# A change to a kernel

A Trainium2 kernel in Tile for eight cores. Each change is traced through the code before it is run; then its result is given, and at the end why.

## The inputs

From the reference program:

~~~python
kernel_name = 'mk_adaln_ffn_d1_seqx_r4_bf0c65'
~~~

The reference program's inputs, by name, type and shape, before any split over the cores:

~~~text
x: bfloat16 [32, 64, 1024]
cond_128: bfloat16 [32, 128]
fside_S_0: bfloat16 [64]
L0_cond_weight: bfloat16 [64, 16, 9]
L0_cond_c_weight: bfloat16 [64, 128]
L0_ffn_A_w: bfloat16 [512, 1024]
L0_ffn_B_w: bfloat16 [1024, 512]
L0_ffn_Wq_w: bfloat16 [16, 1024]
L0_ffn_keys: bfloat16 [64, 16]
~~~

## The kernel

This version passes the check below.

~~~python
import concourse.bass as bass
import concourse.tile as tile
from concourse import mybir
from concourse.libnrt import PhysicalAddress, logical_to_physical_core_id
from concourse.kernels.custom_comms.operand import get_peer_info
from concourse.masks import make_identity
BF = mybir.dt.bfloat16
F16 = mybir.dt.float16
F32 = mybir.dt.float32
I32 = mybir.dt.int32
ALU = mybir.AluOpType
ACTF = mybir.ActivationFunctionType
ET = mybir.EngineType
R = 8
NB = 4
L = 1024
HS = 2.0 ** -6
MS = 2.0 ** 8
XW = L + 8
NP = 4
N_WARM = 5
def input_shard_spec():
    ranks = ("core_a", "core_b", "hbm")
    return {"x": (ranks, None, None), "cond_128": (ranks, None), "L0_ffn_B_w": (ranks, None)}
def kernel(tc, ins, outs):
    nc = tc.nc
    x, cond, bias = ins["x"], ins["cond_128"], ins["fside_S_0"]
    cw, ccw = ins["L0_cond_weight"], ins["L0_cond_c_weight"]
    A, B = ins["L0_ffn_A_w"], ins["L0_ffn_B_w"]
    Wq, keys = ins["L0_ffn_Wq_w"], ins["L0_ffn_keys"]
    out = outs[0]
    with (
        tc.sbuf_pool(name="consts", bufs=1) as cp,
        tc.sbuf_pool(name="work", bufs=2) as wp,
        tc.psum_pool(name="ps", bufs=1) as pp,
        tc.manual_schedule(engines={ET.PE, ET.SP, ET.Activation, ET.DVE}),
    ):
        xc = [cp.tile([128, 2, XW], BF, name=f"xc{i}") for i in range(2)]
        w_sb = cp.tile([64, 144], BF, name="w_sb")
        a_d = [cp.tile([128, 4, 256], BF, name=f"a_d{r}") for r in range(2)]
        Ad = A[:, :].rearrange("(a i r) (k f) -> k r i a f", i=32, r=4, k=4)
        a_sb = cp.tile([128, 2, 1024], BF, name="a_sb")
        Av = A[:, :].rearrange("(p rr) d -> p rr d", rr=4)
        nc.sync.dma_start(w_sb[:], cw[:, :, :].rearrange("o c k -> o (c k)"))
        for xt in xc:
            nc.vector.memset(xt[:, :, 0:4], 0.0)
            nc.vector.memset(xt[:, :, L + 3:XW], 0.0)
        ones = cp.tile([128, 128], BF, name="ones")
        nc.vector.memset(ones[:], 1.0)
        dummy = cp.tile([128, 512], BF, name="dummy")
        nc.vector.memset(dummy[:], 0.0)
        tiny = cp.tile([1, 1], F32, name="tiny")
        nc.scalar.activation(tiny[:], ones[0:1, 0:1], ACTF.Exp)
        xv = x[:, :, :].rearrange("n c l -> c n l")
        def load_x(n0, t):
            nc.sync.dma_start(xc[n0 // 2][t:128:2, :, 4 - t:4 - t + L], xv[:, n0:n0 + 2, :])
        b_sb = cp.tile([128, 64], BF, name="b_sb")
        nc.vector.memset(b_sb[:], 0.0)
        cc_sb = cp.tile([68, 128], BF, name="cc_sb")
        keys_sb = cp.tile([64, 16], BF, name="keys_sb")
        wq_sb = cp.tile([16, 1024], BF, name="wq_sb")
        bw_sb = cp.tile([128, 512], BF, name="bw_sb")
        xr = cp.tile([128, 2, 1024], BF, name="xr")
        xrv = x[:, :, :].rearrange("(t n) c l -> (n c) t l", t=2)
        load_x(0, 0)
        load_x(0, 1)
        nc.sync.dma_start(cc_sb[0:64, :], ccw[:, :])
        nc.sync.dma_start(keys_sb[:], keys[:, :])
        nc.sync.dma_start(bw_sb[:], B[:, :])
        nc.sync.dma_start(a_sb[:, 0, :], Av[:, 2, :])
        nc.sync.dma_start(a_sb[:, 1, :], Av[:, 3, :])
        def load_d(r):
            for k in range(4):
                nc.sync.dma_start(a_d[r][32 * k:32 * k + 32], Ad[k, r])
        load_d(0)
        load_d(1)
        load_x(2, 0)
        load_x(2, 1)
        nc.sync.dma_start(xr[:, 0, :], xrv[:, 0, :])
        ident = cp.tile([128, 128], BF, name="ident")
        make_identity(nc, ident[:])
        nc.gpsimd.dma_start(cc_sb[64:68, :], cond[:, :])
        nc.gpsimd.dma_start(b_sb[0:1, :], bias[:].unsqueeze(0))
        nc.gpsimd.dma_start(wq_sb[:], Wq[:, :])
        w4 = cp.tile([64, 10, 16, 2], BF, name="w4")
        nc.vector.memset(w4[:, 0, :, 0], 0.0)
        nc.vector.memset(w4[:, 9, :, 1], 0.0)
        wv = w_sb[:].rearrange("o (c k) -> o k c", k=9)
        nc.vector.tensor_scalar_mul(w4[:, 1:10, :, 0], wv, HS)
        nc.vector.tensor_scalar_mul(w4[:, 0:9, :, 1], wv, HS)
        def warm(k, nm, tag):
            t = pp.tile([128, 512], F32, name=nm, tag=tag)
            for i in range(k):
                nc.tensor.matmul(t[:], lhsT=dummy[:, 0:128], rhs=dummy[:], start=True, stop=True)
        ht = cp.tile([128, 8, NB * 64], F16, name="ht")
        cb = cp.tile([128, 64], F16, name="cb")
        def conv_tiles():
            return [pp.tile([128, 2, 8, 16], F32, name=f"cv{g}", tag=f"C{g}") for g in range(4)]
        def conv(ps, n0, n, first=False):
            for i, s in enumerate([2, 4, 0, 6, -2, 8, -4, 10]):
                q0, q1 = max(0, 2 - s), min(7, 11 - s)
                for g in range(4):
                    r = slice(g * 32, (g + 1) * 32)
                    nc.tensor.matmul(
                        ps[g][:, n, q0:q1 + 1, :].rearrange("m q o -> m (q o)"),
                        lhsT=xc[n0 // 2][r, n, s + 4:s + 5 + 8 * 127:8],
                        rhs=vr[r, s - 2 + q0:s - 1 + q1, :],
                        start=(first and i == 0), stop=False, skip_group_check=True,
                        tile_position=(g * 32, 0),
                    )
        def conv_bias(ps, n0, n, first):
            for g in range(4):
                r = slice(g * 32, (g + 1) * 32)
                k = g * 32 + n0 + n
                nc.tensor.matmul(
                    ps[g][:, n], lhsT=ident[r, k:k + 1].to_broadcast([32, 128]),
                    rhs=cb[r, g * 16:(g + 1) * 16].unsqueeze(1).to_broadcast([32, 8, 16]),
                    start=first, stop=True, skip_group_check=True, tile_position=(g * 32, 0),
                )
        def conv_evac(ps, n0, g, eng):
            dst = ht[:, :, n0 * 64:(n0 + 2) * 64].rearrange("m q (n o) -> m n q o", n=2)
            eng(dst[:, :, :, g * 16:(g + 1) * 16], ps[g][:])
        atp = [cp.tile([128, 8, 128], BF, name=f"atp{r}") for r in range(2)]
        atd = [[cp.tile([128, 128, 2], BF, name=f"atd{r}{u}") for u in range(4)] for r in range(2)]
        bt = cp.tile([128, R, 4, 128], BF, name="bt")
        bm = cp.tile([128, 4, 128], BF, name="bm")
        a32 = [a[:].rearrange("p a f -> p (a f)").bitcast(I32).rearrange(
            "p (b m u) -> p u b m", b=4, u=4) for a in a_d]
        def tr_d(r, u):
            nc.vector.transpose(
                atd[r][u][:].rearrange("m j e -> m (j e)").bitcast(I32), a32[r][:, u])
        bv = bw_sb[:].rearrange("o (j r) -> o r j", r=4)
        av = a_sb[:].rearrange("j r (m p) -> j r p m", p=8)
        def tr_a(r, tag):
            tp = pp.tile([128, 8, 128], BF, name="tp", tag=tag)
            for q in range(8):
                nc.tensor.transpose(tp[:, q, :], av[:, r, 7 - q, :], ident[:])
            return tp
        def ev_a(r, tp, eng):
            eng(atp[r][:], tp[:])
        def tr_b():
            tp = pp.tile([128, 4, 128], BF, name="tpb", tag="T0")
            for r in range(4):
                nc.tensor.transpose(tp[:, r, :], bv[:, r, :], ident[:])
            return tp
        act, dve = nc.scalar.copy, nc.vector.tensor_copy
        zg = cp.tile([128, 4, NB * 64], BF, name="zg")
        y = cp.tile([128, 2, NP, 256], BF, name="y")
        ybuf = cp.tile([128, R - 1, 2, NP, 256], BF, name="ybuf")
        def scores(t):
            tok = slice(t * 128, (t + 1) * 128)
            sc = pp.tile([128, 64], F32, name="sc", tag="G")
            for q in range(8):
                nc.tensor.matmul(sc[:], lhsT=ht[:, q, tok], rhs=mt[:, q, :],
                                 start=(q == 0), stop=(q == 7))
            return sc
        class Router:
            def __init__(self, sc, fill=lambda: None):
                self.sc = sc
                self.m1 = wp.tile([128, 8], F32, name="m1")
                nc.vector.max(self.m1[:], sc[:])
                fill()
                self.nm = wp.tile([128, 1], F32, name="nm")
                self.s1 = wp.tile([128, 64], F32, name="s1")
                nc.vector.tensor_scalar_mul(self.nm[:], self.m1[:, 0:1], -1.0 / (HS * MS))
                nc.vector.match_replace(self.s1[:], self.m1[:], sc[:], -3.0e38)
            def exp(self):
                self.e1 = wp.tile([128, 64], F32, name="e1")
                nc.scalar.activation(self.e1[:], self.sc[:], ACTF.Exp, bias=self.nm[:],
                                     scale=1.0 / (HS * MS))
            def top(self, fill=lambda: None):
                self.m2 = wp.tile([128, 8], F32, name="m2")
                nc.vector.max(self.m2[:], self.s1[:])
                fill()
                self.s2 = wp.tile([128, 64], F32, name="s2")
                nc.vector.match_replace(self.s2[:], self.m2[:], self.s1[:], -3.0e38)
            def gates(self):
                self.g = wp.tile([128, 64, 2], BF, name="g")
                self.gs = wp.tile([128, 1], F32, name="gs")
                nc.vector.scalar_tensor_tensor(
                    out=self.g[:], in0=self.s2[:].unsqueeze(2).to_broadcast([128, 64, 2]),
                    scalar=-3.0e38, in1=self.e1[:].unsqueeze(2).to_broadcast([128, 64, 2]),
                    op0=ALU.is_le, op1=ALU.mult, accum_out=self.gs[:],
                )
            def recip(self):
                self.rs = wp.tile([128, 1], F32, name="rs")
                nc.vector.reciprocal(self.rs[:], self.gs[:])
        def z_tiles(tags):
            return [pp.tile([128, k, 128], F32, name=f"zp{i}", tag=tag)
                    for i, (tag, k) in enumerate(zip(tags, (2, 1, 1)))]
        def ffn_p(t, z, r):
            for q in range(8):
                nc.tensor.matmul(z[0][:, r, :], lhsT=atp[r][:, q, :],
                                 rhs=ht[:, q, t * 128:(t + 1) * 128],
                                 start=(q == 0), stop=(q == 7))
        def ffn_d(t, z, r, us=range(4)):
            for u in us:
                for e in range(2):
                    nc.tensor.matmul(
                        z[1 + r][:, 0, :], lhsT=atd[r][u][:, :, e],
                        rhs=ht[:, 7 - 2 * u - e, t * 128:(t + 1) * 128],
                        start=(u == 0 and e == 0), stop=(u == 3 and e == 1),
                    )
        def expand(r, tag, eng=nc.scalar.mul):
            gp = pp.tile([128, 128], F32, name="gp", tag=tag)
            nc.tensor.matmul(gp[:], lhsT=r.g[:].rearrange("k e r -> k (e r)"), rhs=ident[:],
                             start=True, stop=True)
            r.gs2 = wp.tile([128, 128], F32, name="gs2")
            eng(r.gs2[:], gp[:], 4.0 / HS)
        def gating(t, z, r, i):
            tok = slice(t * 128, (t + 1) * 128)
            r0, k = [(2, 2), (0, 1), (1, 1)][i]
            nc.vector.tensor_tensor(
                out=zg[:, r0:r0 + k, tok], in0=z[i][:],
                in1=r.gs2[:].unsqueeze(1).to_broadcast([128, k, 128]), op=ALU.mult,
            )
        def ffn_out(t, h, tag):
            tok = slice(t * 128, (t + 1) * 128)
            op = pp.tile([128, 256], F32, name="op", tag=tag)
            for nb in (2, 3, 0, 1):
                nc.tensor.matmul(
                    op[:], lhsT=zg[:, nb, tok],
                    rhs=bt[:, 2 * h:2 * h + 2, nb, :],
                    start=(nb == 2), stop=(nb == 1),
                )
            return op
        def y_evac(t, h, op, r):
            nc.vector.scalar_tensor_tensor(
                out=y[:, t, h, :], in0=op[:], scalar=r.rs[:],
                in1=xr[:, t, h * 256:(h + 1) * 256], op0=ALU.mult, op1=ALU.add,
            )
        warm(N_WARM, "warm0", "G")
        vr = cp.tile([128, 10, 16], BF, name="vr")
        vps = pp.tile([128, 10, 16], F32, name="vps", tag="T1")
        for j in range(10):
            for g in range(4):
                nc.tensor.matmul(
                    vps[g * 32:(g + 1) * 32, j, :],
                    lhsT=w4[:, j].rearrange("o c t -> o (c t)"),
                    rhs=ident[0:64, g * 16:(g + 1) * 16], start=True, stop=True,
                    skip_group_check=True, tile_position=(0, g * 32),
                )
        nc.vector.tensor_copy(vr[:], vps[:])
        ctp = pp.tile([128, 128], BF, name="ctp", tag="Z")
        warm(2, "warm1", "G")
        nc.tensor.transpose(ctp[:, 0:68], cc_sb[:], ident[0:68, 0:68])
        ct = cp.tile([128, 64], BF, name="ct")
        cd = cp.tile([128, 4, 32], BF, name="cd")
        nc.vector.memset(cd[:], 0.0)
        nc.vector.tensor_copy(cd[:, :, 0:NB], ctp[:, 64:68].unsqueeze(1).to_broadcast([128, 4, NB]))
        nc.scalar.copy(ct[:], ctp[:, 0:64])
        ktp = pp.tile([128, 128], BF, name="ktp", tag="G")
        nc.tensor.transpose(ktp[0:16, 0:64], keys_sb[:], ident[0:64, 0:64])
        kt = cp.tile([16, 64], BF, name="kt")
        nc.scalar.mul(kt[:], ktp[0:16, 0:64], MS)
        cv = conv_tiles()
        conv(cv, 0, 0, True)
        cbp = pp.tile([128, 64], F32, name="cbp", tag="Z")
        nc.tensor.matmul(cbp[:], lhsT=cd[:].rearrange("k g n -> k (g n)"), rhs=ct[:],
                         start=True, stop=False)
        nc.tensor.matmul(cbp[:], lhsT=ones[:], rhs=b_sb[:], start=False, stop=True)
        nc.scalar.mul(cb[:], cbp[:], HS)
        b_tp = tr_b()
        nc.scalar.copy(bm[:], b_tp[:])
        with tc.collective(replica_groups=[list(range(R))], shared_outs=[bt[:]], sems=1,
                           stream="weights") as bc:
            (recv,) = bc.sems
            inc = bc.remote_dma_broadcast_einops(
                bt[:].rearrange("j r q o -> j r (q o)"), bm[:].rearrange("j q o -> j (q o)"),
                remote_sem=recv, repeat="R p f -> S p R f")
            bc.wait_inc(recv, inc, acquire=[bt[:]])
        conv(cv, 0, 1)
        for n in range(2):
            conv_bias(cv, 0, n, False)
        conv_evac(cv, 0, 0, act)
        for g in range(1, 4):
            conv_evac(cv, 0, g, dve)
        mtp = pp.tile([128, 8, 64], F32, name="mtp", tag="G")
        wqv = wq_sb[:].rearrange("r (m p) -> r p m", p=8)
        for q in range(8):
            nc.tensor.matmul(mtp[:, q, :], lhsT=wqv[:, 7 - q, :], rhs=kt[:], start=True, stop=True)
        mt = cp.tile([128, 8, 64], F16, name="mt")
        nc.scalar.copy(mt[:], mtp[:])
        a0 = tr_a(0, "T0")
        a1 = tr_a(1, "T1")
        ev_a(0, a0, act)
        ev_a(1, a1, act)
        sc = scores(0)
        for u in range(3):
            tr_d(0, u)
        z = z_tiles(["Z", "C1", "G"])
        ffn_d(0, z, 0, (0, 1, 2))
        r0 = Router(sc, lambda: tr_d(0, 3))
        r0.exp()
        r0.top(lambda: tr_d(1, 0))
        tr_d(1, 1)
        r0.gates()
        tr_d(1, 2)
        tr_d(1, 3)
        r0.recip()
        ffn_p(0, z, 0)
        ffn_d(0, z, 0, (3,))
        ffn_p(0, z, 1)
        expand(r0, "C0")
        ffn_d(0, z, 1)
        for i in range(3):
            gating(0, z, r0, i)
        op = ffn_out(0, 0, "T0")
        y_evac(0, 0, op, r0)
        nc.vector.memset(xr[0:1, 1, 0:1], 0.0)
        nc.sync.dma_start(xr[:, 1, :], xrv[:, 1, :])
        op = ffn_out(0, 1, "T1")
        y_evac(0, 1, op, r0)
        cv = conv_tiles()
        for n in range(2):
            conv_bias(cv, 2, n, n == 0)
            conv(cv, 2, n)
        conv_evac(cv, 2, 0, act)
        conv_evac(cv, 2, 2, dve)
        conv_evac(cv, 2, 1, act)
        conv_evac(cv, 2, 3, dve)
        op = ffn_out(0, 2, "T0")
        y_evac(0, 2, op, r0)
        op = ffn_out(0, 3, "T1")
        r1 = Router(scores(1))
        y_evac(0, 3, op, r0)
        r1.exp()
        r1.top()
        r1.gates()
        r1.recip()
        z = z_tiles(["C0", "C1", "C2"])
        ffn_p(1, z, 0)
        ffn_p(1, z, 1)
        ffn_d(1, z, 0)
        expand(r1, "C3")
        ffn_d(1, z, 1)
        for i in range(3):
            gating(1, z, r1, i)
        for h in range(NP):
            op = ffn_out(1, h, ["Z", "T0", "T1", "G"][h])
            y_evac(1, h, op, r1)
        with tc.collective(
            replica_groups=[list(range(R))], shared_outs=[ybuf[:]], sems=4 * NP
        ) as cc:
            ov = out[:, :, :].rearrange(
                "(r t n) c (h l) -> t h (n c) r l", r=R, t=2, h=NP)
            for arm in tc.SwitchCoreId([ET.Pool, ET.SP], n=128):
                rank = arm.logical % R
                base = arm.logical - rank
                pas = [
                    PhysicalAddress.from_phys(
                        logical_to_physical_core_id(base + r, arm.node_id_4, trn_type="TRN2"),
                        node_id=arm.node_id_4)
                    for r in range(R)
                ]
                peers = [get_peer_info(pas[r], pas[0]) for r in range(R)]
                near = [r for r in range(1, R) if peers[r].peer_dma_mask == 0xFFFF]
                far = [r for r in range(1, R) if peers[r].peer_dma_mask != 0xFFFF]
                pieces = [(t, h) for t in range(2) for h in range(NP)]
                if rank:
                    peer = peers[rank]
                    for i, (t, h) in enumerate(pieces):
                        cc.remote_dma(
                            ybuf[:, rank - 1, t, h, :], y[:, t, h, :],
                            remote_sem=cc.sems[2 * i + (rank in far)],
                            pid=peer.peer_pid, routing_id=peer.peer_routing_id,
                            dma_engine_mask=peer.peer_dma_mask,
                        )
                else:
                    cc.wait_entry_barrier(synchronizes=[ybuf[:]])
                    def own(i):
                        t, h = pieces[i]
                        k = 2
                        nc.sync.dma_start(ov[t, h:h + k, :, 0, :].rearrange("h p l -> p h l"),
                                          y[:, t, h:h + k, :])
                    def theirs(i, k, grp):
                        t, h = pieces[i]
                        total = sum(bin(peers[r].peer_dma_mask).count("1") for r in grp)
                        cc.wait_inc(cc.sems[2 * i + k], total,
                                    acquire=[ybuf[:, r - 1, t, h, :] for r in grp])
                        lo = 0
                        for j in range(1, len(grp) + 1):
                            if j == len(grp) or grp[j] != grp[j - 1] + 1:
                                a, b = grp[lo], grp[j - 1] + 1
                                nc.sync.dma_start(ov[t, h, :, a:b, :], ybuf[:, a - 1:b - 1, t, h, :])
                                lo = j
                    for step in ("o0 o2 n0 f0 n1 f1 n2 f2 n3 f3 o4 n4 f4 n5 f5 "
                                 "n6 f6 o6 n7 f7").split():
                        i = int(step[1])
                        if step[0] == "o":
                            own(i)
                        elif step[0] == "n":
                            theirs(i, 0, near)
                        else:
                            theirs(i, 1, far)
~~~

## The check

Each version is built for the chip and then run in the instruction-level simulator with its race detector on. The run must end, and the outputs must be finite and agree with the reference within bounds. A version can fail by a data race, a semaphore race, a deadlock, NaN or inf, wrong values, a read of memory that it has not written, or a refusal by the build. The simulator fills memory that was never written with NaN and refuses most reads of bytes that still belong to an earlier tile. Tile gives a tile its slot at its first write; tiles of one tag take their slots in the order in which the code first writes them, while other ready work may be reordered; a deadlock over slots is found when the kernel is built.

## Change 1, to the kernel above

~~~diff
--- before.py
+++ after.py
@@ -21,7 +21,7 @@
 N_WARM = 5
 def input_shard_spec():
     ranks = ("core_a", "core_b", "hbm")
-    return {"x": (ranks, None, None), "cond_128": (ranks, None), "L0_ffn_B_w": (ranks, None)}
+    return {"x": (ranks, None, None), "cond_128": (ranks, None)}
 def kernel(tc, ins, outs):
     nc = tc.nc
     x, cond, bias = ins["x"], ins["cond_128"], ins["fside_S_0"]
@@ -66,22 +66,23 @@
         load_x(0, 1)
         nc.sync.dma_start(cc_sb[0:64, :], ccw[:, :])
         nc.sync.dma_start(keys_sb[:], keys[:, :])
-        nc.sync.dma_start(bw_sb[:], B[:, :])
         nc.sync.dma_start(a_sb[:, 0, :], Av[:, 2, :])
-        nc.sync.dma_start(a_sb[:, 1, :], Av[:, 3, :])
-        def load_d(r):
-            for k in range(4):
-                nc.sync.dma_start(a_d[r][32 * k:32 * k + 32], Ad[k, r])
-        load_d(0)
-        load_d(1)
+        for k in range(8):
+            if k == 2:
+                nc.sync.dma_start(a_sb[:, 1, :], Av[:, 3, :])
+            nc.sync.dma_start(a_d[k // 4][32 * (k % 4):32 * (k % 4) + 32], Ad[k % 4, k // 4])
+        nc.sync.dma_start(xr[:, 0, 0:512], xrv[:, 0, 0:512])
         load_x(2, 0)
         load_x(2, 1)
-        nc.sync.dma_start(xr[:, 0, :], xrv[:, 0, :])
+        nc.sync.dma_start(xr[:, 0, 512:], xrv[:, 0, 512:])
         ident = cp.tile([128, 128], BF, name="ident")
         make_identity(nc, ident[:])
         nc.gpsimd.dma_start(cc_sb[64:68, :], cond[:, :])
         nc.gpsimd.dma_start(b_sb[0:1, :], bias[:].unsqueeze(0))
         nc.gpsimd.dma_start(wq_sb[:], Wq[:, :])
+        pid = nc.gpsimd.partition_id()
+        nc.gpsimd.dma_start(
+            bw_sb[:], B[:, :].rearrange("(p r) n -> p (r n)", r=R)[:, bass.ds(pid * 512, 512)])
         w4 = cp.tile([64, 10, 16, 2], BF, name="w4")
         nc.vector.memset(w4[:, 0, :, 0], 0.0)
         nc.vector.memset(w4[:, 9, :, 1], 0.0)
@@ -122,8 +123,8 @@
             eng(dst[:, :, :, g * 16:(g + 1) * 16], ps[g][:])
         atp = [cp.tile([128, 8, 128], BF, name=f"atp{r}") for r in range(2)]
         atd = [[cp.tile([128, 128, 2], BF, name=f"atd{r}{u}") for u in range(4)] for r in range(2)]
-        bt = cp.tile([128, R, 4, 128], BF, name="bt")
-        bm = cp.tile([128, 4, 128], BF, name="bm")
+        bt = [cp.tile([128, R, 4, 2, 32], BF, name=f"bt{t}") for t in range(2)]
+        bm = [cp.tile([128, 4, 64], BF, name=f"bm{t}") for t in range(2)]
         a32 = [a[:].rearrange("p a f -> p (a f)").bitcast(I32).rearrange(
             "p (b m u) -> p u b m", b=4, u=4) for a in a_d]
         def tr_d(r, u):
@@ -220,7 +221,7 @@
             for nb in (2, 3, 0, 1):
                 nc.tensor.matmul(
                     op[:], lhsT=zg[:, nb, tok],
-                    rhs=bt[:, 2 * h:2 * h + 2, nb, :],
+                    rhs=bt[h // 2][:, :, nb, h % 2, :].rearrange('j r i -> j i r'),
                     start=(nb == 2), stop=(nb == 1),
                 )
             return op
@@ -260,15 +261,6 @@
                          start=True, stop=False)
         nc.tensor.matmul(cbp[:], lhsT=ones[:], rhs=b_sb[:], start=False, stop=True)
         nc.scalar.mul(cb[:], cbp[:], HS)
-        b_tp = tr_b()
-        nc.scalar.copy(bm[:], b_tp[:])
-        with tc.collective(replica_groups=[list(range(R))], shared_outs=[bt[:]], sems=1,
-                           stream="weights") as bc:
-            (recv,) = bc.sems
-            inc = bc.remote_dma_broadcast_einops(
-                bt[:].rearrange("j r q o -> j r (q o)"), bm[:].rearrange("j q o -> j (q o)"),
-                remote_sem=recv, repeat="R p f -> S p R f")
-            bc.wait_inc(recv, inc, acquire=[bt[:]])
         conv(cv, 0, 1)
         for n in range(2):
             conv_bias(cv, 0, n, False)
@@ -281,7 +273,19 @@
             nc.tensor.matmul(mtp[:, q, :], lhsT=wqv[:, 7 - q, :], rhs=kt[:], start=True, stop=True)
         mt = cp.tile([128, 8, 64], F16, name="mt")
         nc.scalar.copy(mt[:], mtp[:])
-        a0 = tr_a(0, "T0")
+        b_tp = tr_b()
+        def share_b(t):
+            nc.scalar.copy(bm[t][:], b_tp[:, :, 64 * t:64 * t + 64])
+            with tc.collective(replica_groups=[list(range(R))], shared_outs=[bt[t][:]], sems=1,
+                               stream=f"weights{t}") as bc:
+                (recv,) = bc.sems
+                inc = bc.remote_dma_broadcast_einops(
+                    bt[t][:].rearrange("j r q h i -> j r (q h i)"),
+                    bm[t][:].rearrange("j q o -> j (q o)"),
+                    remote_sem=recv, repeat="R p f -> S p R f")
+                bc.wait_inc(recv, inc, acquire=[bt[t][:]])
+        share_b(0)
+        a0 = tr_a(0, "Z")
         a1 = tr_a(1, "T1")
         ev_a(0, a0, act)
         ev_a(1, a1, act)
@@ -298,6 +302,7 @@
         tr_d(1, 2)
         tr_d(1, 3)
         r0.recip()
+        share_b(1)
         ffn_p(0, z, 0)
         ffn_d(0, z, 0, (3,))
         ffn_p(0, z, 1)
~~~

### Trace

1. The hunks, in order.
 - The input spec drops `L0_ffn_B_w`, so each core receives the whole of B.
 - The SP loads: `bw_sb` leaves the list, the `a_d` loop is flattened with `a_sb[:, 1]` at k == 2, and the `xr[:, 0]` load splits at column 512.
 - Pool gains `partition_id()` and a load of `bw_sb` at a run-time column.
 - `bt` and `bm` become lists of two: `[128, 8, 4, 2, 32]` and `[128, 4, 64]`.
 - `ffn_out` takes a new strided rhs.
 - The old broadcast block goes. `tr_b` (T0) moves behind `mt`, `share_b(0)` follows it, and `tr_a(0)` goes from T0 to Z.
 - `share_b(1)` comes after `r0.recip()`. The streams are `weights0` and `weights1`, one semaphore each.

2. B's shape. The old `bw_sb[:] <- B[:, :]` filled [128, 512] from a shard over 8 ranks, so the whole is [1024, 512]. `"(p r) n -> p (r n)", r=R` gives p = 128 and a row of 4096. The strides are 512 for r and 1 for n, which merge into one run. The slice starts at `pid * 512`: core 0 takes 0..511, core 3 takes 1536..2047, core 7 takes 3584..4095, which ends exactly at 4096. Partition p therefore holds B row 8p + pid, and the shape is [128, 512] on both sides.

3. Does `pid` equal the slot that the broadcast uses? The replica group is `list(range(R))`, so group position and core number coincide for cores 0..7, and the last collective uses `arm.logical % R` in the same way. How `partition_id()` gets its value is not in the printed lines. With eight cores, 0..7 is the natural range, and nothing printed contradicts it.

4. Do the new rows end in the right columns? `tr_b` gives tp[j, q, o] = bw[o, 4j + q] = B[8o + pid, 4j + q]. `bm[t]` takes o = 64t..64t+63, so its shape [128, 4, 64] matches the source slice. The broadcast writes `bt[t]` as "j r (q h i)", 4·2·32 = 256, from "j (q o)", 4·64 = 256, so o' = 32h + i. Hence bt[t][j, R, q, h', i] = B[8(64t + 32h' + i) + R, 4j + q], whose row is 512t + 256h' + 8i + R.
 - h = 0: t 0, h' 0, rows 0..255.
 - h = 1: t 0, h' 1, rows 256..511.
 - h = 3: t 1, h' 1, rows 768..1023.

 `'j r i -> j i r'` makes column 8i + R, in ascending row order. This equals the old order, where `bt[:, 2h:2h+2, nb, :]` gave rows 256h..256h+255. The values agree.

5. Is that rhs legal? Its partition is j in dim 0. The free dims are i (32, step 1) and r (8, step 4·2·32 = 256 elements), all inside one row of 2048 elements. It has 256 columns against `op[128, 256]`, 1 KiB of one bank. The Trainium skill's SBUF page says that partitions come from dim 0 alone and later dims step along the partition; both later dims do so, and 7·256 + 3·64 + 32 + 31 = 2047 stays within the row.

6. The flattened loads. k = 0 gives a_d[0][0:32] from Ad[0, 0]; k = 3 gives a_d[0][96:128] from Ad[3, 0]; k = 4 gives a_d[1][0:32] from Ad[0, 1]; k = 7 gives a_d[1][96:128] from Ad[3, 1]. These are the pairs that `load_d(0)` and `load_d(1)` made. The `xr` halves 0:512 and 512:1024 cover the row, before `y_evac(0, h)` reads columns 256h..256h+255. All eight pieces and both halves have a writer.

7. PE's read of `bw_sb` now depends on a Pool DMA. Pool runs `make_identity`, three small loads, then this one, none of which needs a PE result. `tr_b` reads the same tile name, so the tracked dependency holds it until the load completes. The DMA does not transpose, so the Pool queue may issue it.

8. PSUM tags with one slot each. T0: `b_tp` is now its first tile, read by ACT in `share_b(0)` and again in `share_b(1)`. The next T0 tile is `ffn_out(0, 0, "T0")`. Could it take the bank before the second read? The copy in `share_b(1)` reads `b_tp`, so that copy is an accessor that the release must follow. The reverse question, a cycle: ACT's copy of `bm[1]` needs only `b_tp`, finished long before, and follows `r0.exp()`, which needs `sc` and `nm`, neither of which needs T0. PE reaches `ffn_out` afterwards, so no wait closes a ring.

9. Z: `ctp`, `cbp`, then the new `tp` (8·128·2 = 2048 bytes, exactly one bank), then zp0. `tp` waits for `nc.scalar.mul(cb[:], cbp[:], HS)`, issued earlier on ACT. zp0 is first written by `ffn_p(0, z, 0)`, after `ev_a(0, a0, act)`. `ffn_d(0, z, 0, (0, 1, 2))` writes z[1] in C1, released by the conv evacuations, so it does not touch Z. T1 keeps vps, then `a1`. First writes agree with code order.

10. Bank conflicts: while ACT copies `bm[0]` from T0, PE writes Z and T1. While ACT copies `bm[1]`, PE may write Z and C1. Each live tile has its own bank. A bf16 read of PSUM by ACT at column 64, byte 128 of each 256-byte run, is element aligned.

11. The removed block took its `wait_inc(recv, inc, acquire=[bt[:]])` with it. Each `share_b(t)` brings its own, with its own semaphore and `acquire=[bt[t][:]]`. `ffn_out(0, 0)` and `(0, 1)` read bt[0]; h = 2 and 3 read bt[1], after both calls in the code. Can one increment satisfy the other wait? `recv` comes from a separate collective with `sems=1` in a separate stream, so the counts do not mix by the printed lines. The entry barriers inside the collectives are not printed.

12. Cross-core waiting: a core's send t needs its own `bm[t]`. Even if one engine does send 0, wait 0, send 1, wait 1 in order, every wait 0 needs only sends 0, and each send 0 precedes any wait. `bm[1]` comes from ACT through `r0.exp()`, which needs no `bt`. The order terminates on eight cores. No `bt[t]` byte is written or read locally before its broadcast.

13. Space: two `bt` of 4096 bytes replace one of 8192, and two `bm` of 512 replace one of 1024, so there is no growth. No use of the old `bt[:]` or `load_d` remains.

14. Weighing: no fault emerged. The riskiest new access is the Pool load at `pid * 512`, closed by the row of 4096 with pid in 0..7; next is the long-lived `b_tp`, closed by the release, which must follow the copy in `share_b(1)`. What stays open is the builder's handling of the run-time slice and of the two extra streams. The forecast is a pass.

Verdict before the run: it passes the check (chance of passing: 79 in 100).

### Result

The version passed the check.

## Why change 1 passed

A near version read memory that it had not written, or went out of bounds:

~~~text
concourse.bass_interp.WorkerFailure: Worker process crashed during simulation: 1 (exit code 1), 2 (exit code 1), 3 (exit code 1), 4 (exit code 1), 5 (exit code 1), 6 (exit code 1), 7 (exit code 1), 8 (exit code 1)
Worker 1 raised ValueError: bw_sb_127: access pattern [[16384, 4], [1, 16384]] at element offset 0, with 2-byte elements, spans bytes [0, 32768) of each partition, counted from the tensor's first byte there, but the tensor's bytes there are [0, 1024). On trn2 a run past the end does not wrap into the next partition: it lands on whatever is allocated after the tensor in the same one. Keep the access inside the tensor, or allocate one tensor that covers the whole range
[cut]
~~~

From that version to this one:

~~~diff
--- before.py
+++ after.py
@@ -83,7 +83,5 @@
         pid = nc.gpsimd.partition_id()
         nc.gpsimd.dma_start(
-            bw_sb[:].rearrange("(h i) n -> h i n", h=NP),
-            B[:, :].rearrange("(h r i) n -> h r i n", r=R, i=32)[:, bass.ds(pid, 1), :, :]
-            .rearrange("h r i n -> h (r i) n"))
+            bw_sb[:], B[:, :].rearrange("(p r) n -> p (r n)", r=R)[:, bass.ds(pid * 512, 512)])
         w4 = cp.tile([64, 10, 16, 2], BF, name="w4")
         nc.vector.memset(w4[:, 0, :, 0], 0.0)
@@ -224,5 +222,5 @@
                 nc.tensor.matmul(
                     op[:], lhsT=zg[:, nb, tok],
-                    rhs=bt[h // 2][:, :, nb, h % 2, :],
+                    rhs=bt[h // 2][:, :, nb, h % 2, :].rearrange('j r i -> j i r'),
                     start=(nb == 2), stop=(nb == 1),
                 )
~~~

The easiest place to break is the new Pool load into `bw_sb`, because the spec no longer shards B and each core must pick its own 128 rows. The passing line writes plain `bw_sb[:]`: partition in dim 0, 512 bf16 elements, 1024 bytes. The source row is 8·512 = 4096 elements, and `bass.ds(pid * 512, 512)` ends at 4096 for pid 7.

The near version viewed the destination as `bw_sb[:].rearrange("(h i) n -> h i n", h=NP)`. Dim 0 then has four steps of 32·512 = 16384 elements, and i and n merge into one run of 16384 elements, 32768 bytes, inside a partition where the tensor has only 1024 bytes. That is the message's `[[16384, 4], [1, 16384]]` and `[0, 32768)`. The deciding rule is in the message and in the Trainium skill's DMA page: an SBUF access takes its partition from dim 0 only, and later dims run on inside that partition.

The new row choice changes the order. Partition p holds B row 8p + pid, so `bt[t]` at sender R and o = 32h' + i holds row 512t + 256h' + 8i + R. `.rearrange('j r i -> j i r')` makes column 8i + R, in ascending row order. Without it the near version's order, 32R + i, would remain and the values would be misplaced (not run).

On a chip. No chip run of this version is shown, and a pass in the simulator leaves that open.

The trace in hindsight. The forecast was right. Steps 2 and 4 decided it: the load has `[128, 512]` on both sides, and the column order 8i + R follows from the new rows. Step 14 rested the load on the source row of 4096; the near run shows that the destination's partition dim was the sharper risk, which step 2 covered only by its shape. Step 3 rested on an unprinted `partition_id()`, step 11 on unprinted entry barriers. The pass settles, in the simulator, the run-time slice, the core numbering and the two extra streams.

To carry over. When a DMA into SBUF is regrouped so that each core picks its own rows, check that the SBUF side steps partitions in dim 0 only, and then that every later reader is reordered to the new row mapping.
